# Post-norm transformer layer with decayed causal attention and gated feed-forward

A Trainium2 kernel in Tile, and a series of changes to it. Each change is traced through the code, then its result is given.

The kernel processes 32 sequences as 16 pairs. `project` makes queries and keys split into high and low parts, `row_maxima` and `maxima_to_rows` put the negated row maxima back into the stacked queries, and `weigh` and `outputs` form exponentials, numerators and denominators. `finish` and `first_norm` add the output projection to the residual `xb` and normalise; `turn`, `feed` and `last` run the feed-forward network, the second norm and the store. `step(n)` interleaves generators so that pair `n` is weighed while pair `n + 1` gets its maxima, pair `n + 2` is projected and earlier pairs finish. The `InOrder` wrappers keep the PE, vector, scalar and sync instructions in program order, while the recorded accesses of each tile supply the waits that the data needs and the pools `ps_s` (three slots of two banks) and `ps_w` (two slots of one bank) share PSUM.

## The reference

~~~python
import numpy as np
import jax
import jax.numpy as jnp
def _softmax(x, axis=-1):
    return jax.nn.softmax(x, axis=axis)
def _gelu(x):
    return jax.nn.gelu(x, approximate=True)
def _silu(x):
    return jax.nn.silu(x)
def _sigmoid(x):
    return jax.nn.sigmoid(x)
def _layernorm(x, axis=-1, eps=1e-05):
    m = jnp.mean(x, axis=axis, keepdims=True)
    v = jnp.var(x, axis=axis, keepdims=True)
    return (x - m) / jnp.sqrt(v + eps)
def _scatter_add(tgt, idx, src, axis=0):
    return tgt.at[idx].add(src)
def _segment_sum(src, seg, n):
    return jax.ops.segment_sum(src, seg, n)
kernel_name = 'mk_seq_postln_d1_jaxref_r8_642313'
def setup_inputs(seed: int=0):
    np.random.seed(seed)
    _w = jnp.asarray
    def _L0_attn_setup():
        import jax, jax.numpy as jnp
        import numpy as np
        D_MODEL = 128
        NUM_HEADS = 16
        HEAD_DIM = D_MODEL // NUM_HEADS
        ALPHA = 1.0
        key = jax.random.key(seed)
        ks = jax.random.split(key, 9)
        B, T, D = (2, 256, D_MODEL)
        s = 1.0 / np.sqrt(D)
        inp = {'x': jax.random.normal(ks[0], (B, T, D), dtype=jnp.float32), 'Wq': jax.random.uniform(ks[1], (D, D), jnp.float32, -s, s), 'bq': jax.random.uniform(ks[2], (D,), jnp.float32, -s, s), 'Wk': jax.random.uniform(ks[3], (D, D), jnp.float32, -s, s), 'bk': jax.random.uniform(ks[4], (D,), jnp.float32, -s, s), 'Wv': jax.random.uniform(ks[5], (D, D), jnp.float32, -s, s), 'bv': jax.random.uniform(ks[6], (D,), jnp.float32, -s, s), 'Wo': jax.random.uniform(ks[7], (D, D), jnp.float32, -s, s), 'bo': jax.random.uniform(ks[8], (D,), jnp.float32, -s, s)}
        return inp
    _L0_attn_in = _L0_attn_setup()
    def _L0_ffn_setup():
        import jax, jax.numpy as jnp
        import numpy as np
        D_IN, D_HID = (128, 512)
        def _ternary(key, shape):
            return jax.random.randint(key, shape, -1, 2).astype(jnp.float32)
        def _tlin(x, w, s):
            return jnp.einsum('bsi,oi->bso', x, w) * s
        key = jax.random.key(seed)
        ks = jax.random.split(key, 12)
        inv = lambda fan: 1.0 / np.sqrt(fan).astype(np.float32)
        return {'x': jax.random.normal(ks[0], (4, 256, D_IN), dtype=jnp.float32), 'w1_w': _ternary(ks[1], (D_HID, D_IN)), 'w1_s': jax.random.uniform(ks[2], (D_HID,), dtype=jnp.float32) * inv(D_IN), 'w2_w': _ternary(ks[3], (D_HID, D_IN)), 'w2_s': jax.random.uniform(ks[4], (D_HID,), dtype=jnp.float32) * inv(D_IN), 'h1_w': _ternary(ks[5], (D_HID, D_HID)), 'h1_s': jax.random.uniform(ks[6], (D_HID,), dtype=jnp.float32) * inv(D_HID), 'h2_w': _ternary(ks[7], (D_HID, D_HID)), 'h2_s': jax.random.uniform(ks[8], (D_HID,), dtype=jnp.float32) * inv(D_HID), 'w3_w': _ternary(ks[9], (D_IN, D_HID)), 'w3_s': jax.random.uniform(ks[10], (D_IN,), dtype=jnp.float32) * inv(D_HID)}
    _L0_ffn_in = _L0_ffn_setup()
    _d = {'L0_attn_x': _L0_attn_in['x'], 'L0_attn_Wq': _L0_attn_in['Wq'], 'L0_attn_bq': _L0_attn_in['bq'], 'L0_attn_Wk': _L0_attn_in['Wk'], 'L0_attn_bk': _L0_attn_in['bk'], 'L0_attn_Wv': _L0_attn_in['Wv'], 'L0_attn_bv': _L0_attn_in['bv'], 'L0_attn_Wo': _L0_attn_in['Wo'], 'L0_attn_bo': _L0_attn_in['bo'], 'L0_ffn_w1_w': _L0_ffn_in['w1_w'], 'L0_ffn_w1_s': _L0_ffn_in['w1_s'], 'L0_ffn_w2_w': _L0_ffn_in['w2_w'], 'L0_ffn_w2_s': _L0_ffn_in['w2_s'], 'L0_ffn_h1_w': _L0_ffn_in['h1_w'], 'L0_ffn_h1_s': _L0_ffn_in['h1_s'], 'L0_ffn_h2_w': _L0_ffn_in['h2_w'], 'L0_ffn_h2_s': _L0_ffn_in['h2_s'], 'L0_ffn_w3_w': _L0_ffn_in['w3_w'], 'L0_ffn_w3_s': _L0_ffn_in['w3_s']}
    _x0 = _d['L0_attn_x']
    _d['L0_attn_x'] = jax.random.normal(jax.random.fold_in(jax.random.key(seed), 1), (32, 256, 128), dtype=_x0.dtype)
    del _x0
    return _d
def reference(L0_attn_x, L0_attn_Wq, L0_attn_bq, L0_attn_Wk, L0_attn_bk, L0_attn_Wv, L0_attn_bv, L0_attn_Wo, L0_attn_bo, L0_ffn_w1_w, L0_ffn_w1_s, L0_ffn_w2_w, L0_ffn_w2_s, L0_ffn_h1_w, L0_ffn_h1_s, L0_ffn_h2_w, L0_ffn_h2_s, L0_ffn_w3_w, L0_ffn_w3_s):
    def _L0_attn_ref(x, Wq, bq, Wk, bk, Wv, bv, Wo, bo):
        import jax, jax.numpy as jnp
        import numpy as np
        D_MODEL = 128
        NUM_HEADS = 16
        HEAD_DIM = D_MODEL // NUM_HEADS
        ALPHA = 1.0
        B, T, D = x.shape
        H, hd = (NUM_HEADS, HEAD_DIM)
        def split_heads(y):
            return y.reshape(B, T, H, hd).transpose(0, 2, 1, 3)
        Q = split_heads(x @ Wq.T + bq)
        K = split_heads(x @ Wk.T + bk)
        V = split_heads(x @ Wv.T + bv)
        scores = jnp.einsum('bhid,bhjd->bhij', Q, K) / jnp.sqrt(jnp.float32(hd))
        t = jnp.arange(T)
        delta = t[:, None] - t[None, :]
        causal_mask = delta < 0
        decay = jnp.where(causal_mask, 0.0, -delta.astype(jnp.float32) ** ALPHA)
        scores = jnp.where(causal_mask, -jnp.inf, scores) + decay
        attn = jax.nn.softmax(scores, axis=-1)
        out = jnp.einsum('bhij,bhjd->bhid', attn, V)
        out = out.transpose(0, 2, 1, 3).reshape(B, T, D)
        return out @ Wo.T + bo
    def _L0_ffn_ref(x, w1_w, w1_s, w2_w, w2_s, h1_w, h1_s, h2_w, h2_s, w3_w, w3_s):
        import jax, jax.numpy as jnp
        import numpy as np
        D_IN, D_HID = (128, 512)
        def _ternary(key, shape):
            return jax.random.randint(key, shape, -1, 2).astype(jnp.float32)
        def _tlin(x, w, s):
            return jnp.einsum('bsi,oi->bso', x, w) * s
        h = jax.nn.silu(_tlin(x, w1_w, w1_s)) * _tlin(x, w2_w, w2_s)
        h = jax.nn.gelu(_tlin(h, h1_w, h1_s), approximate=False)
        h = jax.nn.gelu(_tlin(h, h2_w, h2_s), approximate=False)
        return _tlin(h, w3_w, w3_s)
    x = L0_attn_x
    x = _layernorm(x + _L0_attn_ref(x, L0_attn_Wq, L0_attn_bq, L0_attn_Wk, L0_attn_bk, L0_attn_Wv, L0_attn_bv, L0_attn_Wo, L0_attn_bo), axis=-1)
    x = _layernorm(x + _L0_ffn_ref(x, L0_ffn_w1_w, L0_ffn_w1_s, L0_ffn_w2_w, L0_ffn_w2_s, L0_ffn_h1_w, L0_ffn_h1_s, L0_ffn_h2_w, L0_ffn_h2_s, L0_ffn_w3_w, L0_ffn_w3_s), axis=-1)
    return x
_drawn_inputs = setup_inputs
def setup_inputs(seed=0):
    import zlib
    import numpy as np
    out = dict(_drawn_inputs(seed))
    spreads = {}
    factors = {'L0_attn_bq': 8.0,
     'L0_attn_bk': 8.0,
     'L0_ffn_w1_w': 8.0,
     'L0_ffn_w1_s': 8.0,
     'L0_ffn_w2_w': 8.0,
     'L0_ffn_w2_s': 8.0,
     'L0_ffn_h1_w': 8.0,
     'L0_ffn_h1_s': 8.0,
     'L0_ffn_h2_w': 8.0,
     'L0_ffn_h2_s': 8.0,
     'L0_ffn_w3_w': 8.0,
     'L0_ffn_w3_s': 8.0}
    for name, (base, spread) in spreads.items():
        noise = np.random.default_rng([zlib.crc32(name.encode()), seed]).standard_normal(out[name].shape)
        drawn = base * np.exp(spread * noise) if base else spread * noise
        out[name] = jnp.asarray(drawn.astype(out[name].dtype))
    for name, factor in factors.items():
        out[name] = (out[name] * factor).astype(out[name].dtype)
    return out
~~~

## The kernel

This version passes the check below.

~~~python
from contextlib import ExitStack
import concourse.bass as bass
import concourse.tile as tile
from concourse import mybir
from concourse.masks import make_identity
from concourse._compat import with_exitstack
F32 = mybir.dt.float32
F32R = mybir.dt.float32r
BF16 = mybir.dt.bfloat16
I32 = mybir.dt.int32
AF = mybir.ActivationFunctionType
ALU = mybir.AluOpType
AX = mybir.AxisListType
PSUM = bass.MemoryType.PSUM
P = 128
B, T, D = 32, 256, 128
H, HD = 16, 8
W = 8
PAIRING, ROWS1, ROWS2 = 2, 62, 64
G, C = 4, 4
LEAD, LAG = 2, 3
VHEAD = HD + 1
VSLOT = 3 * VHEAD
VCOLS = H // 2 * VSLOT + 32 + VHEAD - VSLOT
HID = 512
KC = HID // P
NPAIR = B // 2
TOK = 2 * T
NT = TOK // P
BIG = -(2.0**100)
EPS = 1e-5
class InOrder:
    def __init__(self, tc, engine):
        self.tc, self.engine = tc, engine
    def __getattr__(self, name):
        call = getattr(self.engine, name)
        return lambda *args, **kw: self.tc.keep_in_program_order(call(*args, **kw))
@with_exitstack
def tile_attn_ffn(
    ctx: ExitStack,
    tc: tile.TileContext,
    x: bass.AP,
    wqT: bass.AP,
    wkT: bass.AP,
    wvT: bass.AP,
    woT: bass.AP,
    bq: bass.AP,
    bk: bass.AP,
    bv: bass.AP,
    bo: bass.AP,
    w1T: bass.AP,
    w2T: bass.AP,
    h1T: bass.AP,
    h2T: bass.AP,
    w3T: bass.AP,
    s1: bass.AP,
    s2: bass.AP,
    sh1: bass.AP,
    sh2: bass.AP,
    s3: bass.AP,
    out: bass.AP,
):
    nc = tc.nc
    pe, vec, act, sp = (InOrder(tc, e) for e in (nc.tensor, nc.vector, nc.scalar, nc.sync))
    const = ctx.enter_context(tc.tile_pool(name="const", bufs=1))
    xv = x.rearrange("(n t p) d -> n p t d", t=NT, p=P)
    ov = out.rearrange("(n t p) d -> n p t d", t=NT, p=P)
    enter = ctx.enter_context
    xin = [const.tile([P, NT, D], F32, name=f"x{i}") for i in range(4)]
    x1s = [const.tile([P, NT, D], F32, name=f"x1_{i}") for i in range(3)]
    stats = enter(tc.tile_pool(name="stats", bufs=3))
    xtp = enter(tc.tile_pool(name="xtp", bufs=1))
    hlp = enter(tc.tile_pool(name="hlp", bufs=1))
    mp = enter(tc.tile_pool(name="mp", bufs=2))
    def load_x(n):
        t = xin[n % 4]
        sp.dma_start(out=t, in_=xv[n])
        return t
    xs = {0: load_x(0)}
    qs = [const.tile([P, W, TOK], F32R, name=f"qs{i}") for i in range(2)]
    ks = [const.tile([P, W, TOK], F32R, name=f"ks{i}") for i in range(2)]
    sctx = ctx.enter_context(ExitStack())
    setup = sctx.enter_context(tc.tile_pool(name="setup", bufs=1))
    row = setup.tile([P, 1], F32, name="row")
    for p in range(2):
        nc.gpsimd.iota(
            row[64 * p : 64 * p + 64, :], pattern=[[0, 1]], base=0, channel_multiplier=1,
            allow_small_or_imprecise_dtypes=True,
        )
    half = const.tile([P, NT], F32, name="half")
    nc.gpsimd.memset(half, -0.5)
    number = setup.tile([P, TOK], F32, name="number_of")
    nc.gpsimd.iota(
        number, pattern=[[0, 2], [1, T]], base=0, channel_multiplier=0,
        allow_small_or_imprecise_dtypes=True,
    )
    ident = const.tile([P, P], F32, name="ident")
    make_identity(nc, ident)
    ident_b = const.tile([P, P], BF16, name="ident_b")
    nothing = const.tile([P, 1], F32, name="nothing")
    wq_sb = const.tile([P, D], F32, name="wq_sb")
    wk_sb = const.tile([P, D], F32, name="wk_sb")
    bq_sb = const.tile([P, 1], F32, name="bq_sb")
    bk_sb = const.tile([P, 1], F32, name="bk_sb")
    wv_sb = const.tile([P, D], F32, name="wv_sb")
    bv_sb = const.tile([P, D], F32, name="bv_sb")
    wo_sb = const.tile([P, D], F32, name="wo_sb")
    bo_sb = const.tile([P, D], F32, name="bo_sb")
    tri_q = const.tile([P, P], BF16, name="tri_q")
    raws = []
    for src, w_bias, bias, nm, eng in (
        (wqT, bq_sb, bq, "q", act), (wkT, bk_sb, bk, "k", sp),
    ):
        raw = setup.tile([P, D], F32, name=f"raw{nm}")
        eng.dma_start(out=raw, in_=src)
        raws.append(raw)
        for p in range(2):
            eng.dma_start(
                out=w_bias[64 * p : 64 * p + 64, :],
                in_=bias.rearrange("(f p) d e -> p d e f", p=2)[p],
            )
    def prepare(func):
        act.activation(nothing, half[:, 0:1], func)
    prepare(AF.Identity)
    act.dma_start(out=wv_sb, in_=wvT)
    for raw, dst, scale in zip(raws, (wq_sb, wk_sb), (HD**-0.5, 1.0)):
        act.activation(
            dst.rearrange("i (p d g) -> i p d g", p=2, g=W),
            raw.rearrange("i (g p d) -> i p d g", p=2, g=W), AF.Copy, scale=scale,
        )
    act.activation(bq_sb, bq_sb, AF.Copy, scale=HD**-0.5)
    act.dma_start(out=bv_sb, in_=bv.to_broadcast([P, D]))
    act.dma_start(out=bo_sb, in_=bo.to_broadcast([P, D]))
    fills = {}
    def constants(nm, col):
        t = setup.tile([P, TOK], F32, name=f"{nm}const")
        vec.tensor_scalar(t, number, col["lo"], col["value"], ALU.is_ge, ALU.mult)
        vec.scalar_tensor_tensor(t, number, col["hi"], t, ALU.is_le, ALU.mult)
        vec.scalar_tensor_tensor(t, number, col["slope"], t, ALU.mult, ALU.add)
        fills[nm] = t, col["base"]
    def fill(dst, nm, eng, groups=slice(0, W)):
        t, base = fills[nm]
        to = dst[:, groups, :]
        t = t.unsqueeze(1).to_broadcast([P, groups.stop - groups.start, TOK])
        if eng is act:
            act.activation(to, t, AF.Identity, bias=base)
        else:
            eng.tensor_scalar(to, t, base, None, ALU.add)
    def column(nm):
        return setup.tile([P, 1], F32, name=f"col_{nm}")
    q, k = (
        {w: column(f"{nm}_{w}") for w in ("lo", "hi", "value", "slope", "base")} for nm in "qk"
    )
    vec.tensor_scalar(q["base"], row, 0.0, None, ALU.is_equal)
    vec.tensor_scalar(q["slope"], row, 1.0, -1.0, ALU.is_equal, ALU.mult)
    vec.tensor_scalar(q["value"], row, float(W), None, ALU.is_equal)
    for col, at in ((k, 64), (q, 0)):
        for w, first in (("lo", at), ("hi", at + 63)):
            vec.tensor_scalar(col[w], row, float(P), float(first - W * P), ALU.mult, ALU.add)
    vec.scalar_tensor_tensor(q["value"], row, float(W + 1), q["value"], ALU.is_equal, ALU.add)
    vec.tensor_scalar(k["base"], row, float(ROWS1), None, ALU.is_ge)
    vec.tensor_scalar(k["value"], q["value"], BIG, None, ALU.mult)
    vec.tensor_tensor(k["base"], k["base"], q["slope"], ALU.subtract)
    k["slope"] = q["base"]
    constants("k", k)
    fill(ks[0], "k", act)
    make_identity(nc, ident_b)
    nc.gpsimd.memset(tri_q, 0.0)
    nc.gpsimd.affine_select(
        out=tri_q, in_=tri_q, pattern=[[-1, P]], base=0, channel_multiplier=1,
        compare_op=ALU.is_ge, fill=BIG,
    )
    vaug = []
    for i in range(2):
        t = const.tile([P, NT, VCOLS], F32, name=f"vaug{i}")
        nc.gpsimd.memset(t, 0.0)
        for e in range(2):
            at = 2 * e * VHEAD + HD
            nc.gpsimd.memset(t[:, :, at : H // 2 * VSLOT : VSLOT], 1.0)
        vaug.append(t)
    layers = (
        ("w1", w1T, 1, HID), ("w2", w2T, 1, HID), ("h1", h1T, KC, HID), ("h2", h2T, KC, HID),
        ("w3", w3T, KC, D),
    )
    near = {
        nm: const.tile([P, k, o], F32R, name=f"{nm}_near") for nm, _, k, o in layers
    }
    sc = {}
    for nm in ("s1", "s2", "sh1", "sh2"):
        sc[nm] = const.tile([P, KC], F32, name=nm)
    sc["s3"] = const.tile([P, 1], F32, name="s3")
    def load_layers(pool):
        got = {}
        for nm, src, k, o in layers:
            got[nm] = pool.tile([P, k, o], F32, name=f"{nm}_sb")
            sp.dma_start(out=got[nm], in_=src.rearrange("(k p) o -> p k o", p=P))
        return got
    def load_scales():
        for dst, src in (
            (sc["s1"], s1), (sc["s2"], s2), (sc["sh1"], sh1), (sc["sh2"], sh2),
            (sc["s3"], s3.rearrange("o d -> d o")),
        ):
            sp.dma_start(out=dst, in_=src)
    def layernorm(y, dst, nm):
        st = stats.tile([P, NT, 6], F32, name=f"st{nm}", tag="st")
        mv = stats.tile([P, NT, 2], F32, name=f"mv{nm}", tag="mv")
        rs = stats.tile([P, NT], F32, name=f"rs{nm}", tag="rs")
        for t in range(NT):
            vec.bn_stats(st[:, t, :], y[:, t, :])
        for t in range(NT):
            vec.bn_aggr(mv[:, t, :], st[:, t, :])
        vec.tensor_scalar(rs, mv[:, :, 1], EPS, None, ALU.add)
        nc.gpsimd.tensor_tensor(rs, rs, half, ALU.pow)
        yield
        for t in range(NT):
            vec.tensor_scalar(
                dst[:, t, :], y[:, t, :], mv[:, t, 0:1], rs[:, t : t + 1], ALU.subtract, ALU.mult
            )
    ps_s = enter(tc.tile_pool(name="ps_s", bufs=3, space=PSUM))
    ps_w = enter(tc.tile_pool(name="ps_w", bufs=2, space=PSUM))
    def work(nm):
        return ps_w.tile([P, 512], F32, name=nm, tag="work")
    def two(nm):
        return ps_s.tile([P, 2, 512], F32, name=nm, tag="s")
    pairs = {}
    def halves(n, ps, bias, nm):
        pool = setup if n == 1 else hlp
        hi = pool.tile([P, TOK], F32R, name=f"{nm}hi_{n}", tag=f"{nm}hi")
        act.activation(hi, ps, AF.Identity, bias=bias)
        lo = pool.tile([P, TOK], F32R, name=f"{nm}lo_{n}", tag=f"{nm}lo")
        vec.scalar_tensor_tensor(
            lo, ps, bias, hi.bitcast(F32), ALU.add, ALU.subtract
        )
        return hi, lo
    def stack(n, nm, eng=sp):
        for r, part in {
            "q": ((0, 0), (1, 0), (2, 1), (3, 1)), "k": ((0, 0), (2, 0), (1, 1), (3, 1))
        }[nm]:
            eng.dma_start(
                out=pairs[n][nm][PAIRING + r :: W, :, :].bitcast(F32),
                in_=pairs[n][nm + "s"][part].bitcast(F32),
            )
    def project(n):
        xn = xs[n]
        if n + 1 < NPAIR:
            xs[n + 1] = load_x(n + 1)
        pt = work(f"pxT_{n}")
        for t in range(NT):
            pe.transpose(pt[:, t * P : (t + 1) * P], xn[:, t, :], ident)
        xT = xtp.tile([P, TOK], F32, name=f"xT_{n}", tag="xT", bufs=2)
        vec.tensor_copy(xT, pt)
        for t in range(NT):
            nc.gpsimd.tensor_tensor(xn[:, t, :], xn[:, t, :], bo_sb, ALU.add)
        yield
        pq = work(f"pq_{n}")
        pe.matmul(pq, lhsT=wq_sb, rhs=xT, start=True, stop=True)
        q = halves(n, pq, bq_sb, "q")
        yield
        pk = work(f"pk_{n}")
        pe.matmul(pk, lhsT=wk_sb, rhs=xT, start=True, stop=True)
        k = halves(n, pk, bk_sb, "k")
        m = mp.tile([P, 2, 2, H], F32, name=f"m_{n}", tag="m")
        pairs[n] = dict(
            q=qs[n % 2], k=ks[n % 2], qs=q, ks=k, m=m, xT=xT, xb=xs.pop(n)
        )
    def project_values(n):
        xT, v = pairs[n]["xT"], vaug[n % 2]
        pairs[n]["v"] = v
        pv = work(f"pv_{n}")
        for t in range(NT):
            pe.matmul(
                pv[:, t * D : (t + 1) * D], lhsT=xT[:, t * P : (t + 1) * P], rhs=wv_sb,
                start=True, stop=True,
            )
        to = v[:, :, 0 : H // 2 * VSLOT].rearrange("p t (r c k) -> p t r c k", r=2, c=C)
        src = pv.rearrange("p (t r e c d) -> p t r e c d", t=NT, r=2, e=2, c=C)
        bias = bv_sb.rearrange("p (r e c d) -> p r e c d", r=2, e=2, c=C)
        for r in range(2):
            for e in range(2):
                vec.tensor_tensor(
                    to[:, :, r, :, 2 * e * VHEAD : 2 * e * VHEAD + HD], src[:, :, r, e],
                    bias[:, r, e].unsqueeze(1).to_broadcast([P, NT, C, HD]), ALU.add,
                )
    def mask(s, p, first, count):
        rows = slice(64 * p, 64 * p + 64)
        for f in range(2):
            pe.matmul(
                s[64 * f : 64 * f + 64, :, first + 64 * f : first + 64 * f + 64],
                lhsT=ident_b[rows, rows],
                rhs=tri_q[rows, rows].unsqueeze(1).to_broadcast([64, count, 64]),
                start=False, stop=True, tile_position=(64 * p, 64 * f),
            )
    def row_maxima(n, i):
        q, k, m = (pairs[n][w] for w in "qkm")
        mv = m.rearrange("i b c (e p g) -> i e p g b c", e=2, p=2)[:, i // 6]
        a, part = divmod(i, 3)
        if part < 2:
            g = 2 * a + part
            s = two(f"s1_{n}_{g}").rearrange("i p (b j) -> i p b j", b=2)
            for b in range(2):
                for p in range(2):
                    rows = slice(64 * p, 64 * p + ROWS1)
                    pe.matmul(
                        s[:, p, b, :], lhsT=q[rows, g, b * T + P : (b + 1) * T],
                        rhs=k[rows, g, b * T : (b + 1) * T], start=(b == 0), stop=False,
                    )
            for p in range(2):
                mask(s[:, p], p, P, 2)
            vec.tensor_reduce(mv[:, :, g % C, :, 1], s, AX.X, ALU.max, negate=True)
            return
        s = two(f"s1_{n}_{a}d").rearrange("i p (h b j) -> i p h b j", h=2, b=2)
        for h in range(2):
            for b in range(2):
                for p in range(2):
                    rows = slice(64 * p, 64 * p + ROWS1)
                    i0 = b * T
                    pe.matmul(
                        s[:, p, h, b, :], lhsT=q[rows, 2 * a + h, i0 : i0 + P],
                        rhs=k[rows, 2 * a + h, i0 : i0 + P],
                        start=(h == 0 and b == 0), stop=False,
                    )
        for p in range(2):
            mask(s[:, p].rearrange("i h b j -> i (h b) j"), p, 0, 4)
        vec.tensor_reduce(
            mv[:, :, 2 * a % C : 2 * a % C + 2, :, 0], s, AX.X, ALU.max, negate=True
        )
    def maxima_to_rows(n, halves=(0, 1)):
        q, m = pairs[n]["q"], pairs[n]["m"]
        pm = work(f"pm_{n}_{halves[0]}")
        e0, rows = halves[0], W * len(halves)
        for t in range(NT):
            pe.transpose(
                pm[0:rows, t * P : (t + 1) * P],
                m[:, t // 2, t % 2, W * e0 : W * e0 + rows], ident,
            )
        hi = mp.tile([H, TOK], F32R, name=f"mhi_{n}_{e0}", tag="mhi", bufs=1)
        act.copy(hi[0:rows, :], pm[0:rows, :])
        lo = mp.tile([H, TOK], F32R, name=f"mlo_{n}_{e0}", tag="mlo", bufs=1)
        vec.tensor_tensor(
            lo[0:rows, :], pm[0:rows, :], hi[0:rows, :].bitcast(F32), ALU.subtract
        )
        for i, e in enumerate(halves):
            for r, part in enumerate((hi, lo)):
                sp.dma_start(
                    out=q[ROWS1 + r :: 64, C * e : C * e + C, :].bitcast(F32),
                    in_=part[W * i : W * i + W, :].bitcast(F32),
                )
    def weigh(n, i):
        q, k = (pairs[n][w] for w in "qk")
        a, part = divmod(i, 3)
        es = pairs[n].setdefault(("e", a), [])
        if part < 2:
            g = 2 * a + part
            s = two(f"s2_{n}_{g}").rearrange("j p (b i) -> j p b i", b=2)
            for b in range(2):
                for p in range(2):
                    rows = slice(64 * p, 64 * p + ROWS2)
                    pe.matmul(
                        s[:, p, b, :], lhsT=k[rows, g, b * T : b * T + P],
                        rhs=q[rows, g, b * T : (b + 1) * T], start=(b == 0), stop=(b == 1),
                    )
            e = ep.tile([P, 2, 2, T], F32, name=f"e_{n}_{g}", tag="e")
            on_diagonal = e[:, :, :, 0:P].rearrange("j p b i -> j (p b) i")
        else:
            s = two(f"s2_{n}_{a}d").rearrange("j p (h b i) -> j p h b i", h=2, b=2)
            for h in range(2):
                for b in range(2):
                    for p in range(2):
                        rows = slice(64 * p, 64 * p + ROWS2)
                        j0 = b * T + P
                        pe.matmul(
                            s[:, p, h, b, :], lhsT=k[rows, 2 * a + h, j0 : j0 + P],
                            rhs=q[rows, 2 * a + h, j0 : j0 + P],
                            start=(h == 0 and b == 0), stop=(h == 1 and b == 1),
                        )
            e = ep.tile([P, 2, 2, 2, P], F32, name=f"e_{n}_{a}d", tag="e")
            on_diagonal = e.rearrange("j p h b i -> j (p h b) i")
        act.activation(e, s, AF.Exp)
        nc.gpsimd.affine_select(
            out=on_diagonal, in_=on_diagonal, pattern=[[0, on_diagonal.shape[1]], [1, P]],
            base=0, channel_multiplier=-1, compare_op=ALU.is_ge, fill=0.0,
        )
        es.append(e)
    def outputs(n, a):
        v = pairs[n]["v"]
        *first, second = pairs[n][("e", a)]
        r, e = divmod(a, 2)
        if e == 0:
            pairs[n]["pa"] = work(f"pa_{n}_{r}").rearrange("c (b i) -> c b i", b=2)
        pa = pairs[n]["pa"]
        for jc in range(2):
            for b in range(2):
                for c in range(C):
                    h, p = c // 2, c % 2
                    at = VSLOT * (C * r + c) + VHEAD * e
                    pe.matmul(
                        pa[32 * c : 32 * (c + 1), b, jc * P :],
                        lhsT=v[:, 2 * b + jc, at : at + 32],
                        rhs=second[:, p, h, b, :] if jc else first[h][:, p, b, :],
                        start=(e == b == jc == 0), stop=(e == b == jc == 1),
                        tile_position=(0, 32 * c),
                    )
            if jc == 0:
                yield
        if e == 0:
            return
        oT = op.tile([P, TOK], F32, name=f"oT_{n}_{r}", tag="oT", bufs=1)
        act.copy(oT, pa.rearrange("c b i -> c (b i)"))
        yield
        if r == 0:
            pairs[n]["on"] = op.tile([P, NT, D], F32, name=f"on_{n}", tag="on", bufs=1)
        on = pairs[n]["on"].rearrange("i t (r e c d) -> i t r e c d", r=2, e=2, c=C)
        po = work(f"pt_{n}_{r}").rearrange("i (t c k) -> i t c k", t=NT, c=C)
        for t in range(NT):
            pe.transpose(po[:, t].rearrange("i c k -> i (c k)"), oT[:, t * P : (t + 1) * P], ident)
        yield
        rec = mp.tile([P, NT, C, 2], F32, name=f"rec_{n}_{r}", tag="rec")
        vec.reciprocal(rec, po[:, :, :, HD : HD + VHEAD + 1 : VHEAD])
        for e in range(2):
            vec.tensor_tensor(
                on[:, :, r, e], po[:, :, :, VHEAD * e : VHEAD * e + HD],
                rec[:, :, :, e : e + 1].to_broadcast([P, NT, C, HD]), ALU.mult,
            )
    def finish(n):
        on = pairs[n]["on"]
        pt = work(f"pon_{n}")
        for t in range(NT):
            pe.transpose(pt[:, t * P : (t + 1) * P], on[:, t, :], ident)
        onT = op.tile([P, TOK], F32, name=f"onT_{n}", tag="onT", bufs=1)
        vec.tensor_copy(onT, pt)
        yield
        po = work(f"po_{n}")
        for t in range(NT):
            pe.matmul(
                po[:, t * D : (t + 1) * D], lhsT=onT[:, t * P : (t + 1) * P], rhs=wo_sb,
                start=True, stop=True,
            )
        y = pairs[n]["xb"]
        vec.tensor_tensor(y, po.rearrange("p (t d) -> p t d", d=D), y, ALU.add)
    def first_norm(n):
        x1 = x1s[n % 3]
        yield from layernorm(pairs[n]["xb"], x1, f"a_{n}")
        pairs[n] = dict(x1=x1)
    def turn(n, exact):
        pt = work(f"px1T_{n}")
        for t in range(NT):
            pe.transpose(pt[:, t * P : (t + 1) * P], pairs[n]["x1"][:, t, :], ident)
        x1T = xtp.tile([P, 2, TOK], F32R, name=f"x1T_{n}", tag="x1T")
        if exact:
            act.copy(x1T[:, 0, :], pt)
            vec.tensor_tensor(x1T[:, 1, :], pt, x1T[:, 0, :].bitcast(F32), ALU.subtract)
        else:
            x1T = x1T.bitcast(F32)
            vec.tensor_copy(x1T[:, 0, :], pt)
        pairs[n]["x1T"] = x1T
    def product(ps, w, parts, start, stop):
        for i, part in enumerate(parts):
            pe.matmul(
                ps, lhsT=w, rhs=part, start=start and i == 0,
                stop=stop and i == len(parts) - 1,
            )
    def feed(n, exact, ws, hp, gp):
        final = n == NPAIR - 1
        even, odd = ("odd", "even") if final else ("even", "odd")
        x1T = pairs[n]["x1T"]
        parts = range(2 if exact else 1)
        kind = F32R if exact else F32
        h = hp.tile([P, len(parts), KC, TOK], kind, name=f"h0_{n}", tag=even)
        for o in range(KC):
            cols = slice(o * P, (o + 1) * P)
            pab = two(f"pw_{n}_{o}")
            pa, pb = pab[:, 0, :], pab[:, 1, :]
            product(pa, ws["w1"][:, 0, cols], [x1T[:, i, :] for i in parts], True, True)
            product(pb, ws["w2"][:, 0, cols], [x1T[:, i, :] for i in parts], True, True)
            sg = gp.tile([P, TOK], F32, name=f"sg_{n}_{o}", tag="sg")
            act.activation(sg, pa, AF.Silu, scale=sc["s1"][:, o : o + 1])
            whole = gp.tile([P, TOK], F32, name=f"h0w_{n}_{o}", tag="whole") if exact else h[:, 0, o, :]
            vec.scalar_tensor_tensor(
                whole, pb, sc["s2"][:, o : o + 1], sg, ALU.mult, ALU.mult
            )
            if exact:
                vec.tensor_copy(h[:, 0, o, :], whole)
                (nc.gpsimd if o < (1 if final else 2) else vec).tensor_tensor(
                    h[:, 1, o, :], whole, h[:, 0, o, :].bitcast(F32), ALU.subtract
                )
            yield
        prepare(AF.Gelu)
        for w, s, nm, tag in (
            (ws["h1"], sc["sh1"], "odd", odd), (ws["h2"], sc["sh2"], "even", even)
        ):
            got = hp.tile([P, len(parts), KC, TOK], kind, name=f"h{nm}_{n}", tag=tag)
            for os in ((0, 1), (2,), (3,)):
                both = two(f"p{nm}_{n}_{os[0]}")
                ph = {o: both[:, o - os[0], :] for o in os}
                for k in range(KC):
                    for i in parts:
                        for o in os:
                            pe.matmul(
                                ph[o], lhsT=w[:, k, o * P : (o + 1) * P], rhs=h[:, i, k, :],
                                start=k == i == 0, stop=k == KC - 1 and i == parts[-1],
                            )
                for o in os:
                    yield
                    if not exact:
                        act.activation(got[:, 0, o, :], ph[o], AF.Gelu, scale=s[:, o : o + 1])
                        continue
                    whole = gp.tile([P, TOK], F32, name=f"{nm}w_{n}_{o}", tag="whole")
                    hi, lo = (got[:, i, o, :] for i in range(2))
                    hasty = nm == "even" and o == KC - 1
                    if not hasty:
                        act.activation(hi, ph[o], AF.Gelu, scale=s[:, o : o + 1])
                    act.activation(whole, ph[o], AF.Gelu, scale=s[:, o : o + 1])
                    if hasty:
                        vec.tensor_copy(hi, whole)
                    vec.tensor_tensor(lo, whole, hi.bitcast(F32), ALU.subtract)
            h = got
        if n < NPAIR - 2:
            prepare(AF.Exp)
        elif not final:
            prepare(AF.Silu)
        pairs[n]["h"] = h
    def inexact_weights():
        found = const.tile([P, 11], F32, name="found")
        at = 0
        for nm, *_ in layers:
            rows = [t[nm].rearrange("p k o -> p (k o)") for t in (loaded, near)]
            for c in range(0, rows[0].shape[1], HID):
                whole, part = (t[:, c : c + HID] for t in rows)
                act.copy(part, whole)
                differ = once.tile([P, HID], F32, name=f"differ_{at}", tag="differ")
                vec.scalar_tensor_tensor(
                    differ, whole, 1.0, part.bitcast(F32), ALU.mult, ALU.not_equal,
                    accum_out=found[:, at : at + 1],
                )
                at += 1
                yield
        ones_col = const.tile([P, 1], F32, name="ones_col")
        nc.gpsimd.memset(ones_col, 1.0)
        count = work("pcount")
        pe.matmul(count[0:1, 0:11], lhsT=ones_col, rhs=found, start=True, stop=True)
        total = const.tile([1, 1], F32, name="total")
        vec.tensor_reduce(total, count[0:1, 0:11], AX.X, ALU.add)
        number = const.tile([1, 1], I32, name="number")
        vec.tensor_copy(number, total)
        pairs["inexact"] = number
    def last(n, exact, ws, gp):
        h = pairs[n]["h"]
        pT = work(f"pw3_{n}")
        for k in range(KC):
            parts = [h[:, i, k, :] for i in range(2 if exact else 1)]
            product(pT, ws["w3"][:, k, :], parts, k == 0, k == KC - 1)
        yT = gp.tile([P, TOK], F32, name=f"yT_{n}", tag="sg")
        act.activation(yT, pT, AF.Copy, scale=sc["s3"])
        yield
        po = work(f"py_{n}").rearrange("p (t d) -> p t d", d=D)
        for t in range(NT):
            pe.transpose(po[:, t, :], yT[:, t * P : (t + 1) * P], ident)
        y = yp.tile([P, NT, D], F32, name=f"y2_{n}", tag="y")
        vec.tensor_tensor(y, po, pairs[n]["x1"], ALU.add)
        z = yp.tile([P, NT, D], F32, name=f"z_{n}", tag="z")
        yield
        yield from layernorm(y, z, f"f_{n}")
        sp.dma_start(out=ov[n], in_=z)
        del pairs[n]
    def run(gen):
        for _ in gen:
            pass
    ahead = project(0)
    next(ahead)
    constants("q", q)
    fill(qs[0], "q", vec)
    run(ahead)
    stack(0, "q", sp)
    stack(0, "k", act)
    fill(ks[1], "k", nc.gpsimd)
    ahead = project(1)
    next(ahead)
    fill(qs[1], "q", vec)
    run(ahead)
    stack(1, "q", sp)
    stack(1, "k", act)
    project_values(0)
    for a in range(G):
        act.dma_start(
            out=wo_sb[C * HD * a : C * HD * (a + 1), :],
            in_=woT[:, :, a, :].rearrange("c d o -> (c d) o"),
        )
    sctx.close()
    ep = enter(tc.tile_pool(name="ep", bufs=5))
    op = enter(tc.tile_pool(name="op", bufs=2))
    yp = enter(tc.tile_pool(name="yp", bufs=2))
    lctx = ctx.enter_context(ExitStack())
    once = lctx.enter_context(tc.tile_pool(name="once", bufs=1))
    for i in range(6):
        row_maxima(0, i)
    project_values(1)
    maxima_to_rows(0, (0,))
    loaded = load_layers(once)
    for i in range(6, 3 * G):
        row_maxima(0, i)
    maxima_to_rows(0, (1,))
    load_scales()
    for i in range(LEAD):
        row_maxima(1, i)
    def step(n, exact=None, ws=None, hp=None, gp=None):
        side = iter(())
        settling = (
            last(n - 2, exact, ws, gp) if n > 1 else first_norm(0) if n else inexact_weights()
        )
        ahead = project(n + 2) if n + 2 < NPAIR else iter(())
        for i in range(3 * G):
            weigh(n, i)
            j = i + {0: LEAD, 1: -LAG}.get(n, 0)
            if n + 1 < NPAIR and 0 <= j < 3 * G:
                row_maxima(n + 1, j)
            next(side, None)
            if n and i == 9:
                turn(n - 1, exact)
            if i in ((0, 2) if n > 1 else (0, 2, 4, 6)) if n else i < 11:
                next(settling, None)
            if i in ((3, 4, 5) if n == 1 else (1, 3, 5)):
                next(ahead, None)
            if i % 3 == 2:
                run(side)
                side = outputs(n, i // 3)
            if n == 0 and i == 3 * G - LEAD:
                maxima_to_rows(1)
        if n < 2:
            run(settling)
        run(ahead)
        if n + 2 < NPAIR:
            stack(n + 2, "q")
            stack(n + 2, "k", sp if n else act)
        def rest():
            for _ in range(3):
                next(side)
                yield
            if n == 1:
                for i in range(3 * G - LAG, 3 * G):
                    row_maxima(2, i)
                    yield
            if 0 < n < NPAIR - 1:
                maxima_to_rows(n + 1)
            run(side)
            yield
            if n + 2 < NPAIR:
                project_values(n + 2)
                yield
            last_steps = finish(n)
            next(last_steps)
            yield
            yield from last_steps
            if n:
                yield
                yield from first_norm(n)
            if n == NPAIR - 1:
                yield
                turn(n, exact)
            if n > 1:
                yield
                yield from settling
        if n:
            prepare(AF.Silu)
        due = rest()
        for _ in feed(n - 1, exact, ws, hp, gp) if n else ():
            next(due, None)
        run(due)
    def others(exact, ws, hp, gp):
        for n in range(1, NPAIR):
            step(n, exact, ws, hp, gp)
        settling = last(NPAIR - 2, exact, ws, gp)
        for i, _ in enumerate(feed(NPAIR - 1, exact, ws, hp, gp)):
            if i in (3, 4, 8, 9):
                next(settling, None)
        run(last(NPAIR - 1, exact, ws, gp))
    step(0)
    inexact = nc.values_load(
        pairs.pop("inexact"), min_val=0, max_val=P * HID * 11,
        skip_runtime_bounds_check_because="it is only compared with zero",
    )
    lctx.close()
    kept = dict(xs), {n: dict(pair) for n, pair in pairs.items()}
    with tc.If(inexact == 0) as branch:
        with tc.tile_pool(name="hp", bufs=1) as hp, tc.tile_pool(name="gp", bufs=2) as gp:
            others(True, near, hp, gp)
    xs.update(kept[0])
    pairs.update(kept[1])
    with branch.Else():
        with (
            tc.tile_pool(name="ws", bufs=1) as wp, tc.tile_pool(name="hp", bufs=1) as hp,
            tc.tile_pool(name="gp", bufs=1) as gp,
        ):
            others(False, load_layers(wp), hp, gp)
def kernel(**inputs):
    import numpy as np
    import concourse.bacc as bacc
    from concourse.bass_utils import run_bass_kernel_spmd as run
    a = {k.split("_", 1)[1]: np.asarray(v) for k, v in inputs.items()}
    def heads(w):
        w = w.reshape(G, C, HD, *w.shape[1:])
        return w.transpose(1, 2, 0, *range(3, w.ndim))
    def scale(s):
        return s.reshape(KC, P).T
    ins = {
        "x": a["attn_x"].reshape(B * T, D),
        "wqT": a["attn_Wq"].T,
        "wkT": a["attn_Wk"].T,
        "wvT": a["attn_Wv"].T,
        "woT": heads(a["attn_Wo"].T),
        "bq": heads(a["attn_bq"]),
        "bk": heads(a["attn_bk"]),
        "bv": a["attn_bv"].reshape(1, D),
        "bo": a["attn_bo"].reshape(1, D),
        "w1T": a["ffn_w1_w"].T,
        "w2T": a["ffn_w2_w"].T,
        "h1T": a["ffn_h1_w"].T,
        "h2T": a["ffn_h2_w"].T,
        "w3T": a["ffn_w3_w"].T,
        "s1": scale(a["ffn_w1_s"]),
        "s2": scale(a["ffn_w2_s"]),
        "sh1": scale(a["ffn_h1_s"]),
        "sh2": scale(a["ffn_h2_s"]),
        "s3": a["ffn_w3_s"].reshape(1, D),
    }
    nc = bacc.Bacc("TRN2", target_bir_lowering=False, num_devices=1)
    arrays, args = {}, []
    for name, v in ins.items():
        v = np.ascontiguousarray(v)
        arrays[f"in_{name}_dram"] = v
        args.append(
            nc.dram_tensor(
                f"in_{name}_dram", v.shape, mybir.dt.from_np(v.dtype), kind="ExternalInput"
            ).ap()
        )
    args.append(nc.dram_tensor("out_dram", (B * T, D), F32, kind="ExternalOutput").ap())
    with tile.TileContext(nc) as tc:
        tile_attn_ffn(tc, *args)
    r = run(nc, [arrays], core_ids=[0])
    return r.results[0]["out_dram"].reshape(B, T, D)
~~~

## The check

Each version is built for the chip and then run in the instruction-level simulator with its race detector on. The run must end, and the outputs must be finite and agree with the reference within bounds. A version can fail by a data race (a PSUM bank conflict among them), a semaphore race, a deadlock, NaN or inf, wrong values, a read of memory that it has not written, or a refusal by the build. The simulator fills memory that was never written with NaN and refuses most reads of bytes that still belong to an earlier tile. Tile gives a tile its slot at its first write; tiles of one tag take their slots in the order in which the code first writes them, while other ready work may be reordered; a deadlock over slots is found when the kernel is built.

## Change 1, to the kernel above

~~~diff
--- before.py
+++ after.py
@@ -173,10 +173,7 @@
     vaug = []
     for i in range(2):
         t = const.tile([P, NT, VCOLS], F32, name=f"vaug{i}")
-        nc.gpsimd.memset(t, 0.0)
-        for e in range(2):
-            at = 2 * e * VHEAD + HD
-            nc.gpsimd.memset(t[:, :, at : H // 2 * VSLOT : VSLOT], 1.0)
+        nc.gpsimd.memset(t, 1.0)
         vaug.append(t)
     layers = (
         ("w1", w1T, 1, HID), ("w2", w2T, 1, HID), ("h1", h1T, KC, HID), ("h2", h2T, KC, HID),
@@ -226,13 +223,19 @@
     def halves(n, ps, bias, nm):
         pool = setup if n == 1 else hlp
         hi = pool.tile([P, TOK], F32R, name=f"{nm}hi_{n}", tag=f"{nm}hi")
-        act.activation(hi, ps, AF.Identity, bias=bias)
+        if bias is None:
+            act.copy(hi, ps)
+        else:
+            act.activation(hi, ps, AF.Identity, bias=bias)
         lo = pool.tile([P, TOK], F32R, name=f"{nm}lo_{n}", tag=f"{nm}lo")
         vec.scalar_tensor_tensor(
-            lo, ps, bias, hi.bitcast(F32), ALU.add, ALU.subtract
+            lo, ps, 0.0 if bias is None else bias, hi.bitcast(F32), ALU.add, ALU.subtract
         )
         return hi, lo
-    def stack(n, nm, eng=sp):
+    def stack(n, nm, eng=sp, e=None):
+        groups, rows = slice(0, W), slice(0, P)
+        if e is not None:
+            groups, rows = slice(C * e, C * e + C), slice(64 * e, 64 * e + 64)
         for r, part in {
             "q": ((0, 0), (1, 0), (2, 1), (3, 1)), "k": ((0, 0), (2, 0), (1, 1), (3, 1))
         }[nm]:
~~~

The change fills each `vaug` tile with 1.0 in one `memset`, lets `halves` take a `bias` of None, and gives `stack` an `e` argument. Two things are to be checked: whether `halves` gives the same `hi` and `lo` for the biases `project` passes, and whether the `vaug` columns that `project_values` leaves unwritten contribute what `pa` needs when both values of `e` accumulate.

`project` calls `halves(n, pq, bq_sb, "q")` and `halves(n, pk, bk_sb, "k")`, so `bias` is never None. The `else` branch issues the former `act.activation`, and the conditional operand evaluates to `bias`. The `groups` and `rows` computed in `stack` enter no DMA. `hi` and `lo` are unchanged, and this place holds.

A slot of `vaug` has `VSLOT` = 27 columns. `project_values` writes columns 0 to 7 for `e` = 0 and 18 to 25 for `e` = 1. Columns 8 and 26 need 1.0 for the denominators, and columns 9 to 17 need 0.0. `outputs` reads 32 columns from `VHEAD * e`, and `start=(e == b == jc == 0)` sums both passes into the same rows of `pa`.

For `e` = 1, columns 9 to 17 feed rows 0 to 8. With 1.0 there, each row gains S1, the weight sum of that head. `rec` and the multiply then give (N0 + S1) / (S0 + S1) where N0 / S0 is due. Rows 9 to 17 gain S0 likewise, so every head's output is wrong.

Verdict: it gives wrong values.

Result: the version gave wrong values.

~~~text
output 0 (32, 256, 128): relative error 4.211e-01 (under 2e-2 is asked for); farthest at (23, 238, 28): -1.7908004522323608 for 2.2962839603424072
~~~

## Change 2, to the kernel above

~~~diff
--- before.py
+++ after.py
@@ -413,7 +413,6 @@
         po = work(f"pt_{n}_{r}").rearrange("i (t c k) -> i t c k", t=NT, c=C)
         for t in range(NT):
             pe.transpose(po[:, t].rearrange("i c k -> i (c k)"), oT[:, t * P : (t + 1) * P], ident)
-        yield
         rec = mp.tile([P, NT, C, 2], F32, name=f"rec_{n}_{r}", tag="rec")
         vec.reciprocal(rec, po[:, :, :, HD : HD + VHEAD + 1 : VHEAD])
         for e in range(2):
@@ -492,12 +491,12 @@
             for os in ((0, 1), (2,), (3,)):
                 both = two(f"p{nm}_{n}_{os[0]}")
                 ph = {o: both[:, o - os[0], :] for o in os}
-                for k in range(KC):
-                    for i in parts:
-                        for o in os:
-                            pe.matmul(
-                                ph[o], lhsT=w[:, k, o * P : (o + 1) * P], rhs=h[:, i, k, :],
-                                start=k == i == 0, stop=k == KC - 1 and i == parts[-1],
+                for ks in ((0, 1, 2), (3,)):
+                    for o in os:
+                        for k in ks:
+                            product(
+                                ph[o], w[:, k, o * P : (o + 1) * P],
+                                [h[:, i, k, :] for i in parts], k == 0, k == KC - 1,
                             )
                 for o in os:
                     yield
@@ -616,7 +615,7 @@
             next(side, None)
             if n and i == 9:
                 turn(n - 1, exact)
-            if i in ((0, 2) if n > 1 else (0, 2, 4, 6)) if n else i < 11:
+            if i in (0, 2, 4, 6) if n else i < 11:
                 next(settling, None)
             if i in ((3, 4, 5) if n == 1 else (1, 3, 5)):
                 next(ahead, None)
@@ -632,23 +631,21 @@
             stack(n + 2, "q")
             stack(n + 2, "k", sp if n else act)
         def rest():
-            for _ in range(3):
-                next(side)
-                yield
+            yield from side
+            yield
             if n == 1:
                 for i in range(3 * G - LAG, 3 * G):
                     row_maxima(2, i)
                     yield
             if 0 < n < NPAIR - 1:
                 maxima_to_rows(n + 1)
-            run(side)
+                yield
+            last_steps = finish(n)
+            next(last_steps)
             yield
             if n + 2 < NPAIR:
                 project_values(n + 2)
                 yield
-            last_steps = finish(n)
-            next(last_steps)
-            yield
             yield from last_steps
             if n:
                 yield
@@ -656,9 +653,6 @@
             if n == NPAIR - 1:
                 yield
                 turn(n, exact)
-            if n > 1:
-                yield
-                yield from settling
         if n:
             prepare(AF.Silu)
         due = rest()
~~~

The change reorders the `h1` and `h2` matmuls in `feed`, drops a `yield` in `outputs`, moves `finish(n)` earlier in `rest`, and advances `settling` only inside the main loop for `n > 1`. Two things are to be checked: whether each `ph[o]` accumulates every `k` in one group, started and stopped once, and whether four `next(settling, None)` calls carry `last(n - 2)` to its end.

Each `ph[o]` is 512 fp32 columns, one 2 KiB bank. For a given `o`, `k` runs 0, 1, 2 and then 3, and `product` sets `start` only at `k == 0` with `i == 0` and `stop` only at `k == KC - 1` with the last part. In the pair `(0, 1)`, the start of `o` = 1 falls between `k` = 2 and `k` = 3 of `o` = 0. The Trainium skill's page "PSUM — Partial Sum Buffer" states that a first matmul clears bits only in its own bank, so the partial sum of `o` = 0 survives. The loop name `ks` is local to `feed`. All four `k` accumulate in one group.

`last` yields after `yT`, after the add into `y`, and inside `layernorm`. Calls at `i` 0, 2, 4 and 6 pass these three points; the fourth issues the normalisation, the store and `del pairs[n]`, and ends it.

`finish(n)` now starts before `project_values(n + 2)`. `pon_{n}` is read before the `yield`, and the single `onT` slot is written once per step and read by the `wo_sb` matmuls that follow.

Verdict: it passes the check.

Result: the version passed the check.

## Change 3, on top of change 2

~~~diff
--- before.py
+++ after.py
@@ -130,7 +130,6 @@
         )
     act.activation(bq_sb, bq_sb, AF.Copy, scale=HD**-0.5)
     act.dma_start(out=bv_sb, in_=bv.to_broadcast([P, D]))
-    act.dma_start(out=bo_sb, in_=bo.to_broadcast([P, D]))
     fills = {}
     def constants(nm, col):
         t = setup.tile([P, TOK], F32, name=f"{nm}const")
@@ -579,6 +578,7 @@
     stack(1, "q", sp)
     stack(1, "k", act)
     project_values(0)
+    act.dma_start(out=bo_sb, in_=bo.to_broadcast([P, D]))
     for a in range(G):
         act.dma_start(
             out=wo_sb[C * HD * a : C * HD * (a + 1), :],
@@ -624,8 +624,7 @@
                 side = outputs(n, i // 3)
             if n == 0 and i == 3 * G - LEAD:
                 maxima_to_rows(1)
-        if n < 2:
-            run(settling)
+        run(settling)
         run(ahead)
         if n + 2 < NPAIR:
             stack(n + 2, "q")
~~~

The change moves the `act.dma_start` that loads `bo_sb` to after `project_values(0)`, and calls `run(settling)` for every `n`. Two things are to be checked: whether `last(n - 2)` has stored `z` and finished with `pairs[n - 2]` exactly once by the end of each `step`, and whether `bo_sb` is written before every `nc.gpsimd.tensor_tensor` in `project` that reads it.

For `n > 1`, `settling` is `last(n - 2, exact, ws, gp)`, which yields three times: after `yT`, after the add into `y`, and inside `layernorm`. The loop calls `next(settling, None)` at `i` 0, 2, 4 and 6. The fourth call issues the normalising `vec.tensor_scalar` instructions, `sp.dma_start(out=ov[n], in_=z)` and `del pairs[n]`, and ends the generator. `run(settling)` then meets an exhausted generator, so each pair is stored once and this place holds.

`project` reads `bo_sb` in four `nc.gpsimd.tensor_tensor` adds before its first `yield`. The first `next(ahead)` of `project(0)` and that of `project(1)` together trace eight reads. The only write of `bo_sb` now stands behind `project_values(0)`. The history therefore holds reads first and a write second: the DMA is made to wait for the eight adds, and none of those eight waits for the DMA.

The first add of `project(0)` thus reads `bo_sb` bytes that nothing has written. A chip would add leftover bytes to the residual of pairs 0 and 1.

Verdict: it reads memory that it has not written, or goes out of bounds.

Result: the version read memory that it had not written, or went out of bounds.

~~~text
RuntimeError: Attempt to read data for sbuf tensor bo_sb_106 (id: 30) accessed memory that's uninitialized
~~~
